# A change to a kernel

A Trainium2 kernel in Tile. Each change is traced through the code before it is run; then its result is given, and at the end why.

## The inputs

The reference program's inputs, by name, type and shape:

~~~text
x: float32 [6250, 256]
src: int32 [100000]
dst: int32 [100000]
edge_weight: float32 [100000]
L0_mix_Wqkv: float32 [768, 256]
L0_mix_bqkv: float32 [768]
L0_mix_Wproj: float32 [256, 256]
L0_mix_bproj: float32 [256]
L0_mix_temperature: float32 [1, 8, 1, 1]
L0_ffn_gate_w: float32 [256, 16]
L0_ffn_gate_b: float32 [16]
L0_ffn_w1: float32 [16, 256, 512]
L0_ffn_b1: float32 [16, 512]
L0_ffn_w2: float32 [16, 512, 256]
L0_ffn_b2: float32 [16, 256]
L0_ffn_gamma: float32 [256]
L0_ffn_beta: float32 [256]
~~~

## The kernel

This version passes the check below. Parts that the changes do not touch are left out, as marked.

~~~python
from contextlib import ExitStack
import concourse.bass as bass
import concourse.tile as tile
from concourse import mybir
from concourse.bass import ds
from concourse.masks import make_identity
from concourse._compat import with_exitstack
F32 = mybir.dt.float32
BF16 = mybir.dt.bfloat16
I32 = mybir.dt.int32
U32 = mybir.dt.uint32
AF = mybir.ActivationFunctionType
ALU = mybir.AluOpType
AX = mybir.AxisListType
PSUM = bass.MemoryType.PSUM
DRAM = bass.MemoryType.DRAM
P = 128
LN_EPS = 1e-5
NORM_EPS = 1e-12
GRP = 4
# ... lines 21 to 26 left out
def gps_kernel(ctx: ExitStack, tc: tile.TileContext, x, src, dst, ew, wqkvT, bqkv, wprojT, bproj,
               temp, gate_w, gate_b, wpack, b2, gamma, beta, out):
    nc = tc.nc
    N, C = x.shape
    H = temp.shape[1]
    D = C // H
    NE = gate_w.shape[1]
    ROW = wpack.shape[1]
    KC = C // P
    FF = next(f for f in range(P, 8192, P) if KC * f + (f // P) * C + f // P == ROW)
    NF = FF // P
    EP, EC = src.shape
    NT = (N + P - 1) // P
    CHM = n_chunks(2 * N, NE)
    SCALE = float(D) ** 0.25
    ND = D // 2 + 1
    NQ = ND * D
    FW = NQ + D + 1
    HH = P // D
    NF2 = H // HH
    FPC = P // D
    NJ = (ND - 1) // FPC
    MAIN = (ND - 1) * D
    TAIL = FW - MAIN
    KG0 = NF2 * TAIL
    HD = D // 2
    assert MAIN == 512 and NJ * FPC == ND - 1 and KG0 + NF2 * (P + 1) <= 512
    NS = EC // COLS
    HC = COLS // 2
    LIST = (SUB + 1) * P
    BROW = LIST + RUN
    NROW = 2 * NT * BROW + P * RUN
    assert EC == NS * COLS and NT <= 64 and EP < P and EP > 96 and N < 2 ** 13
    assert C == KC * P and HH * D == P and NF2 == KC and GRP * P == 512
    def rows_of(t):
        return min(P, N - t * P)
    groups = [list(range(g, min(g + GRP, NT))) for g in range(0, NT, GRP)]
    def rows_dma(eng, dram, sb, g, store):
        full = [t for t in g if rows_of(t) == P]
        if full:
            d = dram[full[0] * P:(full[-1] + 1) * P, :].rearrange("(t p) c -> p t c", p=P)
            s = sb[:, :len(full), :]
            eng.dma_start(d, s) if store else eng.dma_start(s, d)
        for t in g:
            r = rows_of(t)
            if r < P:
                d, s = dram[t * P:t * P + r, :], sb[:r, t - g[0], :]
                eng.dma_start(d, s) if store else eng.dma_start(s, d)
    const = ctx.enter_context(tc.tile_pool(name="const", bufs=1))
    dram = ctx.enter_context(tc.tile_pool(name="dram", bufs=1, space=DRAM))
    big = ctx.enter_context(tc.tile_pool(name="big", bufs=1))
# ... lines 78 to 85 stand in the diff
    acc = big.tile([P, NT, C], F32, name="acc")
    def early(o, dtype=F32):
        return acc.rearrange("p t c -> p (t c)")[:, o * EC:(o + 1) * EC].bitcast(dtype)
    srci, dstl, ewf, tmpi, lanf, dstf = (early(i, t) for i, t in enumerate((I32, I32, F32, I32, F32, F32)))
    nc.sync.dma_start(srci[:EP], src)
    nc.scalar.dma_start(dstl[:EP], dst)
    nc.scalar.dma_start(ewf[:EP], ew)
    ident = const.tile([P, P], F32, name="ident")
    make_identity(nc, ident)
    ones = const.tile([P, P], F32, name="ones")
    nc.vector.memset(ones, 1.0)
    before = const.tile([P, P], F32, name="before")
    nc.gpsimd.affine_select(out=before, in_=ones, pattern=[[1, P]], base=0, channel_multiplier=-1,
                            compare_op=ALU.is_gt, fill=0.0)
    iota = const.tile([P, P], F32, name="iota")
    nc.gpsimd.iota(iota, pattern=[[1, P]], base=0, channel_multiplier=0,
                   allow_small_or_imprecise_dtypes=True)
    pidx = const.tile([P, 1], F32, name="pidx")
    nc.gpsimd.iota(pidx, pattern=[[0, 1]], base=0, channel_multiplier=1,
                   allow_small_or_imprecise_dtypes=True)
    zeros = const.tile([P, 512], F32, name="zeros")
    nc.vector.memset(zeros, 0.0)
    wq = acc[:, NT - 2 * 3:, :].rearrange("p t c -> p (t c)").rearrange("p (k f) -> p k f", k=KC)
    bq = acc[:, NT - 3 * 3:NT - 2 * 3, :].rearrange("p t c -> p (t c)")
    nc.sync.dma_start(wq, wqkvT.rearrange("(k p) f -> p k f", p=P))
    wp = const.tile([P, KC, C], F32, name="wp")
    nc.sync.dma_start(wp, wprojT.rearrange("(k p) f -> p k f", p=P))
    gw = const.tile([P, KC, NE], F32, name="gw")
    nc.sync.dma_start(gw, gate_w.rearrange("(k p) f -> p k f", p=P))
    def row_bcast(v, n, name, t=None):
        if t is None:
            t = const.tile([P, n], F32, name=name)
        nc.sync.dma_start(t, bass.AP(tensor=v.tensor, offset=v.offset, ap=[[0, P], [1, n]]))
        return t
    row_bcast(bqkv, 3 * C, "bq", bq)
    bp = row_bcast(bproj, C, "bp")
    gb = row_bcast(gate_b, NE, "gb")
    gam = row_bcast(gamma, C, "gam")
    bet = row_bcast(beta, C, "bet")
    fac = const.tile([P, 2, H], F32, name="fac")
    nc.sync.dma_start(fac[:, 0], bass.AP(tensor=temp.tensor, offset=temp.offset, ap=[[0, P], [1, H]]))
    nc.vector.tensor_scalar(fac[:, 0], fac[:, 0], SCALE, None, op0=ALU.mult)
    nc.vector.memset(fac[:, 1], SCALE)
    eps = const.tile([P, 2, H], F32, name="eps")
    nc.vector.memset(eps[:, 0], NORM_EPS / SCALE)
    nc.vector.memset(eps[:, 1], NORM_EPS)
    NTE = NT + (-NT) % GRP
# ... lines 133 to 140 stand in the diff
    widx = const.tile([P, CHM], I32, name="widx")
    gidx = const.tile([P, CHM], I32, name="gidx")
    sidx = const.tile([P, CHM], I32, name="sidx")
    jidx = const.tile([P, CHL * WBUF], F32, name="jidx")
    nc.gpsimd.iota(jidx, pattern=[[1, CHL * WBUF]], base=0, channel_multiplier=0,
                   allow_small_or_imprecise_dtypes=True)
    jlane = const.tile([P, CHL, WBUF], F32, name="jlane")
    nc.gpsimd.iota(jlane, pattern=[[1, CHL], [0, WBUF]], base=0, channel_multiplier=0,
                   allow_small_or_imprecise_dtypes=True)
    pone = const.tile([P, 1], F32, name="pone")
    nc.vector.tensor_scalar(pone, pidx, 1.0, None, op0=ALU.add)
    cone = const.tile([P, 2 * NT], F32, name="cone")
    nc.gpsimd.iota(cone, pattern=[[1, 2 * NT]], base=1, channel_multiplier=0,
                   allow_small_or_imprecise_dtypes=True)
    assert P <= 256 and 2 * NT <= 256
# ... lines 156 to 162 stand in the diff
    onesb = const.tile([P, P], BF16, name="onesb")
    nc.vector.memset(onesb, 1.0)
    ctr = const.tile([P, D + D], F32, name="ctr")
    nc.vector.tensor_add(ctr[:, :D], ident[:, 0:D], ident[:, D:2 * D])
    nc.vector.tensor_add(ctr[:, :D], ctr[:, :D], ident[:, 2 * D:3 * D])
    nc.vector.tensor_add(ctr[:, :D], ctr[:, :D], ident[:, 3 * D:4 * D])
    nc.vector.tensor_copy(ctr[:, D:], ctr[:, :D])
    pair = const.tile([P, ND - 1, D], F32, name="pair")
    c0 = ctr[:, :]
    nc.vector.tensor_tensor(
        pair, bass.AP(tensor=c0.tensor, offset=c0.offset, ap=[c0.ap[0], [0, ND - 1], [1, D]]),
        bass.AP(tensor=c0.tensor, offset=c0.offset, ap=[c0.ap[0], [1, ND - 1], [1, D]]), op=ALU.add)
    nc.vector.tensor_copy(pair[:, 0, :], ctr[:, :D])
    pairf = pair.rearrange("p d i -> p (d i)")
    idv = ident.rearrange("p (h c) -> p h c", c=D)
    half = const.tile([P, HH, HD], F32, name="half")
    nc.vector.tensor_add(half, idv[:, :, :HD], idv[:, :, HD:])
    headof = const.tile([P, HH], F32, name="headof")
    nc.vector.tensor_reduce(headof, idv, AX.X, ALU.add)
    headof2 = const.tile([P, HH], F32, name="headof2")
    nc.vector.tensor_reduce(headof2, ident.rearrange("p (a h c) -> p h a c", h=HH, c=HD), AX.XY, ALU.add)
    blk1 = const.tile([P, HH, D], F32, name="blk1")
    nc.vector.tensor_copy(blk1, headof[:, :, None].to_broadcast([P, HH, D]))
    s4 = const.tile([P, 1], F32, name="s4")
    nc.vector.memset(s4, SCALE ** 4)
    qT = [hold[:, GRP * g:GRP * (g + 1), :].rearrange("p t c -> p (t c)")
          .rearrange("p (k n) -> p k n", k=KC) for g in range(len(groups))]
    wsq = const.tile([P, NF2, NJ, P], F32, name="wsq")
    wtl = const.tile([NF2 * HH * HD, NF2, P], F32, name="wtl")
    wlin = const.tile([P, NF2, P], F32, name="wlin")
    wden = const.tile([P, NF2, P], F32, name="wden")
    wcol = const.tile([P, 2, NF2], F32, name="wcol")
    def stats(mv, i, src_ap, r, pool):
        st = pool.tile([P, 6], F32, name="bst", bufs=3)
        nc.vector.bn_stats(st[:r], src_ap)
# ... lines 198 to 207 left out
        o = once[:r, h0:h0 + HH, :]
        nc.vector.tensor_tensor(
            bass.AP(tensor=f.tensor, offset=f.offset,
                    ap=[[f.ap[0][0], r], [FW, HH], [D, ND], [1, D]]),
            bass.AP(tensor=o.tensor, offset=o.offset,
                    ap=[o.ap[0], [o.ap[1][0], HH], [0, ND], [1, D]]),
            bass.AP(tensor=e.tensor, offset=e.offset,
                    ap=[e.ap[0], [e.ap[1][0], HH], [1, ND], [1, D]]),
            op=ALU.mult)
        nc.scalar.copy(f[:r, :, NQ:NQ + D], e[:, :, 0:D])
    nodes = ctx.enter_context(ExitStack())
    edge = nodes.enter_context(tc.tile_pool(name="edge", bufs=1))
    pgn = nodes.enter_context(tc.tile_pool(name="pgnn", bufs=1, space=PSUM))
    dsti = edge.tile([P, NT, SUB], I32, name="dsti")
    lane = edge.tile([P, NT, SUB], F32, name="lane")
    wedge = edge.tile([P, NT, SUB], F32, name="wedge")
    okf = edge.tile([P, 1], F32, name="okf")
    flag = edge.tile([1, 2], I32, name="flag")
    per = 2 * NROW // P
    assert NROW * 2 == per * P
    for e in es_d:
        v = e.rearrange("(p n) -> p n", p=P)
        for o in range(0, per, 2048):
            n = min(2048, per - o)
            z = bass.AP(tensor=zeros.tensor, offset=zeros.offset,
                        ap=[zeros.ap[0], [0, n // 512], [1, 512]]) if n % 512 == 0 else None
            if z is not None:
                nc.gpsimd.dma_start(v[:, o:o + n].rearrange("p (a b) -> p a b", b=512), z)
            else:
                for q in range(o, o + n, 512):
                    m = min(512, o + n - q)
                    nc.gpsimd.dma_start(v[:, q:q + m], zeros[:, :m])
    srt = ExitStack()
    sp = srt.enter_context(tc.tile_pool(name="sort", bufs=1))
# ... lines 242 to 252 stand in the diff
    nc.vector.tensor_copy(binf[:EP], tmpi[:EP])
    nc.vector.tensor_scalar(tmpi[:EP], srci[:EP], P - 1, None, op0=ALU.bitwise_and)
    nc.vector.tensor_copy(lanf[:EP], tmpi[:EP])
    nc.vector.tensor_copy(dstf[:EP], dstl[:EP])
    nc.vector.scalar_tensor_tensor(rec[:EP, :, 0], dstf[:EP], float(P), lanf[:EP], op0=ALU.mult,
                                   op1=ALU.add)
    nc.scalar.copy(rec[:EP, :, 1], ewf[:EP])
    rank = sp.tile([P, EC], F32, name="rank")
    pick = sp.tile([P, NS + 1], BF16, name="pick")
    isrow = sp.tile([P, 1], F32, name="isrow")
    nc.vector.tensor_scalar(isrow, pidx, float(EP), None, op0=ALU.is_equal)
    nc.vector.tensor_copy(pick, isrow.to_broadcast([P, NS + 1]))
    live = sp.tile([P, 1], F32, name="live")
    base = sp.tile([P, 1], F32, name="base")
    upper = sp.tile([P, 1], F32, name="upper")
    spare = sp.tile([P, 1], F32, name="spare")
    nc.vector.tensor_scalar(upper, pidx, 64.0, None, op0=ALU.is_ge)
    nc.vector.scalar_tensor_tensor(spare, upper, -64.0, pidx, op0=ALU.mult, op1=ALU.add)
    nc.vector.tensor_scalar(live, spare, float(NT), None, op0=ALU.is_lt)
    nc.vector.scalar_tensor_tensor(base, upper, float(NT), spare, op0=ALU.mult, op1=ALU.add)
    nc.vector.tensor_scalar(base, base, float(BROW), None, op0=ALU.mult)
    nc.vector.tensor_scalar(spare, pidx, float(RUN), float(2 * NT * BROW), op0=ALU.mult, op1=ALU.add)
    nc.vector.tensor_sub(base, base, spare)
    nc.vector.tensor_mul(base, base, live)
    nc.vector.tensor_add(base, base, spare)
    nc.vector.tensor_scalar(base, base, 2.0, None, op0=ALU.mult)
    nc.vector.tensor_scalar(live, live, -2.0, None, op0=ALU.mult)
    nc.vector.scalar_tensor_tensor(base, live, -float(LIST), base, op0=ALU.mult, op1=ALU.add)
    room = sp.tile([P, 1], F32, name="room")
    nc.vector.memset(room, float(LIST))
    OHB = 5
    ohs, ohfs, crows = [], [], []
    for i in range(OHB):
        ohs.append(sp.tile([P, COLS * NT + 16], BF16, name=f"oh{i}"))
# ... lines 287 to 291 left out
    nc.tensor.matmul(cum, ones, zeros, start=True, stop=False, skip_group_check=True)
    rks, crs, ros, runs, idxs = {}, {}, {}, {}, {}
    def hot(s):
        oh = ohs[s % OHB]
        nc.vector.tensor_tensor(
            oh[:EP, :COLS * NT].rearrange("p (c b) -> p c b", b=NT),
            iota[:EP, None, :NT].to_broadcast([EP, COLS, NT]),
# ... lines 299 to 317 left out
    def place(s):
        rk, oh = rks.pop(s), ohs[s % OHB]
# ... lines 320 to 325 left out
        nc.vector.tensor_tensor(ohr[:EP], iota[:EP, None, :RUN].to_broadcast([EP, COLS, RUN]),
# ... lines 327 to 332 left out
    def collect(s):
        cr, ohf = crs.pop(s), ohfs[s % OHB]
# ... lines 335 to 342 left out
    def evict(s):
        run = sp.tile([P, 2 * RUN], F32, name="run", bufs=4)
        nc.scalar.copy(run, ros.pop(s))
        idx = sp.tile([P, 1], I32, name="idx", bufs=4)
        left = sp.tile([P, 1], F32, name="left", bufs=4)
        nc.scalar.activation(left, cum[:, s:s + 1], AF.Relu, scale=-1.0, bias=room)
        nc.scalar.activation(idx, left, AF.Identity, scale=live, bias=base)
        runs[s], idxs[s] = run, idx
    def scatter(s):
        e = es_d[s % 2]
        nc.gpsimd.indirect_dma_start(
            out=e.rearrange("(n k) -> n k", k=2 * RUN),
            out_offset=bass.IndirectOffsetOnAxis(ap=idxs.pop(s), axis=1), in_=runs.pop(s), in_offset=None)
    lns = {}
    def norm_load(g):
        xg = sp.tile([P, GRP, C], F32, name="xl", bufs=3)
        rows_dma(nc.sync, x, xg, g, False)
        mv = sp.tile([P, GRP, 2], F32, name="mvl", bufs=3)
        if rows_of(g[-1]) < P:
            nc.vector.memset(mv, 1.0)
        lns[g[0]] = xg, mv
    def norm_stats(t):
        xg, mv = lns[t - t % GRP]
        stats(mv, t % GRP, xg[:rows_of(t), t % GRP, :], rows_of(t), sp)
    def norm_out(g):
        xg, mv = lns.pop(g[0])
        n = len(g)
        rows_dma(nc.sync, xb_d, xg, g, True)
        std = sp.tile([P, GRP], F32, name="std", bufs=2)
# ... lines 372 to 375 left out
        nc.vector.reciprocal(std[:, :n], std[:, :n])
        nb = sp.tile([P, GRP], F32, name="nb", bufs=2)
        nc.vector.scalar_tensor_tensor(nb[:, :n], mv[:, :n, 0], -1.0, std[:, :n], op0=ALU.mult,
                                       op1=ALU.mult)
        xo = sp.tile([P, GRP, C], F32, name="xo", bufs=2)
        for i, t in enumerate(g):
            yield
            r = rows_of(t)
            nc.scalar.activation(xo[:r, i, :], xg[:r, i, :], AF.Identity, scale=std[:r, i:i + 1],
# ... lines 385 to 387 left out
    def piece():
        while pieces:
# ... lines 390 to 392 left out
            except StopIteration:
                pieces.pop(0)
    with tc.manual_schedule():
        norm_load(groups[0])
        for s in range(NS + 5):
# ... lines 398 to 412 left out
            if s % 2 == 0 and s // 2 < NT:
                t = s // 2
                if t % GRP == 0 and t // GRP + 1 < len(groups):
                    norm_load(groups[t // GRP + 1])
                norm_stats(t)
                if t == groups[t // GRP][-1]:
                    pieces.append(norm_out(groups[t // GRP]))
# ... lines 420 to 436 left out
    def unpack(b0, n):
# ... lines 438 to 448 left out
        both = gp.tile([P, 7, SUB], I32, name="both", bufs=2)
        nc.vector.tensor_copy(both[:, :n], r[:, :, :, 0])
        nc.vector.tensor_scalar(dsti[:, s, :], both[:, :n], 7, None, op0=ALU.logical_shift_right)
        nc.vector.tensor_scalar(both[:, :n], both[:, :n], P - 1, None, op0=ALU.bitwise_and)
# ... lines 453 to 458 left out
    def fetch(j):
        b, o = divmod(j, SUB)
        m = gp.tile([P, C], F32, name="msg", bufs=10)
        nc.gpsimd.indirect_dma_start(
            out=m, out_offset=None, in_=xn_d,
            in_offset=bass.IndirectOffsetOnAxis(ap=dsti[:, b, o:o + 1], axis=0))
        s = gp.tile([P, P], F32, name="sel", bufs=10)
        nc.vector.tensor_scalar(s, iota, lane[:, b, o:o + 1], wedge[:, b, o:o + 1], op0=ALU.is_equal,
                                op1=ALU.mult)
        msgs[j] = m, s
    def seg(n, ahead=8):
        state["owed"] += n
        while state["owed"] > 0:
# ... lines 472 to 475 left out
            while state["f"] < min(j + ahead + 1, CHE):
                f = state["f"]
                if f % SUB == 0 and batches and batches[0][0] <= f // SUB + 2:
                    unpack(*batches.pop(0))
                fetch(f)
                state["f"] += 1
            m, s = msgs.pop(j)
# ... lines 483 to 487 left out
            if o == SUB - 1:
                r = rows_of(b)
                nc.scalar.copy(acc[:r, b, :], state["ps"][:r])
# ... lines 491 to 497 left out
    for b in range(NF2 + 1):
        nc.tensor.matmul(gram[:, b, :], ones, zeros[:, :512], start=True, stop=False,
# ... lines 500 to 507 left out
    def qkv_load(g):
        xa = work.tile([P, GRP, C], F32, name="xa", bufs=2)
        rows_dma(nc.sync, xn_d, xa, g, False)
        xas[g[0]] = xa
    def turn_x(t):
        r, i = rows_of(t), t % GRP
        if i == 0 and t + GRP < NT:
            qkv_load(groups[t // GRP + 1])
        xTs[t] = transposed(work, pgw, xas[t - i][:r, i, :], r, "xT", "tp")
    def qkv(t):
        r, xT = rows_of(t), xTs.pop(t)
# ... lines 519 to 525 left out
    def biased(t):
        r, o = rows_of(t), qkvs.pop(t)
# ... lines 528 to 533 left out
    def norms(t):
        r, sq = rows_of(t), nrms[t]
# ... lines 536 to 538 left out
    def scaled(t):
        r, nrm, qk = rows_of(t), nrms.pop(t), qks.pop(t)
        nc.vector.tensor_tensor(nrm[:r], nrm[:r], eps[:r].rearrange("p a h -> p (a h)"), op=ALU.max)
        nc.vector.reciprocal(nrm[:r], nrm[:r])
        nc.vector.tensor_mul(nrm[:r], nrm[:r], fac[:r].rearrange("p a h -> p (a h)"))
        ext = work.tile([P, H, D + D // 2], F32, name="ext")
        nc.vector.tensor_mul(ext[:r, :, :D], qk[:r, H:, :], nrm[:r, H:, None].to_broadcast([r, H, D]))
        once = pgw.tile([P, H, D], F32, name="once")
        nc.scalar.copy(once[:r], ext[:r, :, :D])
        nc.scalar.copy(ext[:r, :, D:], ext[:r, :, :D // 2])
        exts[t] = ext, once
        nc.scalar.copy(kns[t % 2][:r, :, :P].rearrange("p f (h d) -> p f h d", d=D),
                       ext[:r, :, :D].rearrange("p (f h) d -> p f h d", f=NF2))
        qn = qns[t] = work.tile([P, H, D], F32, name="qn")
        nc.vector.tensor_mul(qn[:r], qk[:r, :H, :], nrm[:r, :H, None].to_broadcast([r, H, D]))
    def turn_q(t):
        r, gi, i, qn = rows_of(t), t // GRP, t % GRP, qns.pop(t)
# ... lines 556 to 560 left out
    def products(t, hf):
        features(fts[hf], exts[t][1], exts[t][0], hf * HH, rows_of(t))
    def totals(t, hf):
        r, last, vt, f = rows_of(t), t == NT - 1, vts[t], fts[hf]
# ... lines 565 to 573 left out
    def gram_tile(t):
# ... lines 575 to 588 left out
        if t + 1 < NT:
            scaled(t + 1)
# ... lines 591 to 594 left out
    with tc.manual_schedule():
        qkv_load(groups[0])
# ... lines 597 to 602 left out
        scaled(0)
        turn_q(0)
        for t in range(NT):
            if t % 3 == 1 and t // 3 < NE:
                e = t // 3
                nc.sync.dma_start(wp_d[e * P:(e + 1) * P, :ROW], wpack[e * P:(e + 1) * P, :])
                nc.sync.dma_start(wp_d[e * P:(e + 1) * P, ROW:],
# ... lines 610 to 614 left out
    with tc.If(fv > 0):
        with tc.tile_pool(name="all", bufs=1) as ap_, tc.tile_pool(name="all_p", bufs=1, space=PSUM) as app:
            s0 = ap_.tile([P, EC], I32, name="s0")
            d0 = ap_.tile([P, EC], I32, name="d0")
# ... lines 619 to 626 left out
            icol = ap_.tile([P, COLS], I32, name="icol")
            with tc.For_i(0, NT, 1) as fb:
                nc.sync.dma_start(fsum, xb_d[ds(fb * P, P), :])
                with tc.For_i(0, EC, COLS) as fc:
# ... lines 631 to 634 left out
                    for k in range(COLS):
                        fm = ap_.tile([P, C], F32, name="fm", bufs=2)
                        nc.gpsimd.indirect_dma_start(
                            out=fm[:EP], out_offset=None, in_=xn_d,
                            in_offset=bass.IndirectOffsetOnAxis(ap=icol[:EP, k:k + 1], axis=0))
                        fs = ap_.tile([P, P], F32, name="fs", bufs=2)
                        nc.vector.tensor_scalar(fs[:EP], iota[:EP], fcol[:EP, 0, k:k + 1],
# ... lines 642 to 648 left out
    with tc.If(lv > 0):
        with tc.tile_pool(name="last", bufs=1) as lp_, tc.tile_pool(name="last_p", bufs=1, space=PSUM) as lpp_:
            with tc.For_i(0, NT, 1) as fb:
# ... lines 652 to 654 left out
                for i, e in enumerate(es_d):
# ... lines 656 to 661 left out
                li = lp_.tile([P, 3], I32, name="li")
                nc.vector.tensor_copy(li[:, 0:1], lr[:, 0:1])
                nc.vector.tensor_scalar(li[:, 1:2], li[:, 0:1], 7, None, op0=ALU.logical_shift_right)
                nc.vector.tensor_scalar(li[:, 2:3], li[:, 0:1], P - 1, None, op0=ALU.bitwise_and)
# ... lines 666 to 669 left out
                nc.gpsimd.indirect_dma_start(
                    out=lm, out_offset=None, in_=xn_d,
                    in_offset=bass.IndirectOffsetOnAxis(ap=li[:, 1:2], axis=0))
                ls_ = lp_.tile([P, P], F32, name="ls_")
                nc.vector.tensor_scalar(ls_, iota, lf[:, 0:1], lf[:, 1:2], op0=ALU.is_equal, op1=ALU.mult)
# ... lines 675 to 683 left out
    with tc.tile_pool(name="pw", bufs=2, space=PSUM) as pw:
# ... lines 685 to 738 left out
    def base_load(gi):
        if gi < len(groups):
            xg = work.tile([P, GRP, C], F32, name="xg", bufs=2)
            g = groups[gi]
# ... lines 743 to 749 left out
    def start_group(gi):
        g = groups[gi]
        w = sum(rows_of(t) for t in g)
        ps = pb.tile([P, 512], F32, name="fp", bufs=4)
# ... lines 754 to 756 left out
        return dict(gi=gi, g=g, w=w, q=qT[gi], tail=square(ps, w), qf={}, rec={}, y={},
                    oT=work.tile([P, KC, 512], F32, name="oT"))
    def sums_of(G, hf, j):
        w, out = G["w"], []
        for h in range(HH):
            ps = pb.tile([P, 512], F32, name="fp", bufs=4)
# ... lines 763 to 789 left out
    def inverse(G, hf):
# ... lines 791 to 796 left out
        for c in range(0, w, P):
            nc.vector.reciprocal(t[:, c:min(c + P, w)], t[:, c:min(c + P, w)])
    def project(G, i):
        t = G["g"][i]
        r, xg = rows_of(t), xbs[G["gi"]]
# ... lines 802 to 808 left out
        if i == 0:
            G["mv"] = work.tile([P, GRP, 2], F32, name="mv")
            if rows_of(G["g"][-1]) < P:
                nc.vector.memset(G["mv"], 1.0)
        nc.vector.tensor_add(hold[:r, t, :], hold[:r, t, :], acc[:r, t, :])
# ... lines 814 to 816 left out
    def los(t, n):
        t0 = groups[-1][0]
        rows = acc[:, t:t + n, :] if t < t0 else lolast[:, t - t0:t - t0 + n, :]
        return rows.rearrange("p t c -> p (t c)").bitcast(BF16).rearrange("p (c f l) -> p c f l", f=2, l=P)
    due = []
    def split():
        if not due:
            return
        g, rank_, m = due.pop(0)
        ri = work.tile([P, 2, 2 * GRP], I32, name="ri", bufs=1)
# ... lines 827 to 829 left out
        nc.vector.tensor_scalar(ri[:, 1, :m], ri[:, 0, :m], P - 1, None, op0=ALU.bitwise_and)
        lf = work.tile([P, 2 * GRP], F32, name="lf", bufs=1)
        nc.vector.tensor_copy(lf[:, :m], ri[:, 1, :m])
        o = los(g[0], len(g))
        nc.vector.tensor_tensor(o[:, :, 0, :], iota[:, None, :].to_broadcast([P, m, P]),
                                lf[:, :m, None].to_broadcast([P, m, P]), op=ALU.is_equal)
        nc.vector.tensor_tensor(o[:, :, 1, :], o[:, :, 0, :],
                                cone[:, 2 * g[0]:2 * g[0] + m, None].to_broadcast([P, m, P]), op=ALU.mult)
        nc.vector.tensor_scalar(o[:, :, 0, :], o[:, :, 0, :], pone, None, op0=ALU.mult)
    def gate(G):
        g, n, mv = G["g"], len(G["g"]), G["mv"]
        rstd = work.tile([P, GRP], F32, name="rstd")
        nc.vector.tensor_scalar(rstd[:, :n], mv[:, :n, 1], LN_EPS, None, op0=ALU.add)
        nc.scalar.activation(rstd[:, :n], rstd[:, :n], AF.Sqrt)
        yield
        nc.vector.reciprocal(rstd[:, :n], rstd[:, :n])
        nb = work.tile([P, GRP], F32, name="nb")
        nc.vector.scalar_tensor_tensor(nb[:, :n], mv[:, :n, 0], -1.0, rstd[:, :n], op0=ALU.mult,
                                       op1=ALU.mult)
        i8 = work.tile([P, GRP, 8], U32, name="i8")
        def normed(i):
            r, t = rows_of(g[i]), g[i]
            nc.scalar.activation(acc[:r, t, :], hold[:r, t, :], AF.Identity, scale=rstd[:r, i:i + 1],
                                 bias=nb[:r, i:i + 1])
        yield
        normed(0)
        for i, t in enumerate(g):
            r = rows_of(t)
            yield
            tp = pb.tile([P, KC, P], F32, name="tp", tag="gt")
            for k in range(KC):
                nc.tensor.transpose(tp[:, k, :r], acc[:r, t, k * P:(k + 1) * P], ident[:r, :r])
            xT = work.tile([P, KC, P], F32, name="xT", bufs=1)
            nc.scalar.copy(xT[:, :, :r], tp[:, :, :r])
            if i + 1 < n:
                normed(i + 1)
# ... lines 866 to 875 stand in the diff
                nc.tensor.matmul(lg[:r], xT[:, k, :r], gw[:, k, :], start=k == 0, stop=k == KC - 1)
            ls = work.tile([P, NE], F32, name="ls")
            nc.vector.tensor_add(ls[:r], lg[:r], gb[:r])
# ... lines 879 to 885 stand in the diff
            if a < b:
                r = rows_of(g[b - 1])
                nc.vector.tensor_copy(i2[:r, a:b, :], i8[:r, a:b, 0:2])
                nc.vector.tensor_tensor(
                    ohall[:r, g[a]:g[b - 1] + 1, :, :],
                    iota[:r, None, None, :NE].to_broadcast([r, b - a, 2, NE]),
                    i2[:r, a:b, :, None].to_broadcast([r, b - a, 2, NE]), op=ALU.is_equal)
        yield
        rk = pb.tile([P, 2 * GRP + 1, NE], F32, name="rk", tag="gt")
        oh = ohall.rearrange("p t k e -> p (t k) e")[:, 2 * g[0]:, :]
        m = 2 * n
        nc.tensor.matmul(rk[:, :m + 1, :], beforeb, oh[:, 0:m + 1, :], start=True, stop=False,
                         skip_group_check=True)
        for k in range(1, m + 1):
            nc.tensor.matmul(rk[:, k:m + 1, :], onesb, oh[:, 0:m + 1 - k, :], start=False, stop=k == m,
                             skip_group_check=True)
        rt = work.tile([P, 2 * GRP + 1, NE], F32, name="rt", bufs=1)
        yield
        tot = const.tile([P, NE], F32, name=f"tot{len(tots)}")
        nc.vector.tensor_tensor(rt[:, :m + 1, :], rk[:, :m + 1, :],
                                tots[-1][:, None, :].to_broadcast([P, m + 1, NE]), op=ALU.add)
        nc.vector.tensor_copy(tot, rt[:, m, :])
        tots.append(tot)
        nc.vector.tensor_tensor(rt[:, :m, :], rt[:, :m, :], oh[:, :m, :], op=ALU.mult)
        rank_ = rankm[:, g[0]:g[-1] + 1, :].rearrange("p t k -> p (t k)")
        nc.vector.tensor_reduce(rank_, rt[:, :m, :], AX.X, ALU.add)
        due.append((g, rank_, m))
    gates = []
    def tick():
        while gates:
            try:
                next(gates[0])
                return True
            except StopIteration:
                gates.pop(0)
        return False
    with tc.manual_schedule():
        base_load(0)
        prev = last = None
        for gi in range(len(groups)):
            G = start_group(gi)
            for hf in range(NF2):
                for j in range(NJ):
# ... lines 929 to 938 left out
                    if prev and 0 <= i < len(prev["g"]):
                        project(prev, i)
                        if i == len(prev["g"]) - 1:
                            gates.append(gate(prev))
                            xbs.pop(prev["gi"])
# ... lines 944 to 963 left out
    wts = [wtp.tile([P, WROW], F32, name=f"wt{b}") for b in range(WBUF)]
    def weights(j):
        nc.gpsimd.indirect_dma_start(
            out=wts[j % WBUF], out_offset=None, in_=wp_d,
            in_offset=bass.IndirectOffsetOnAxis(ap=widx[:, j:j + 1], axis=0),
            bounds_check=NE * P - 1, oob_is_err=False)
    with tc.tile_pool(name="list", bufs=1) as lp, tc.tile_pool(name="list_p", bufs=1, space=PSUM) as lpp, \
            tc.manual_schedule():
        nci = lp.tile([P, NE], I32, name="nci")
        nc.vector.tensor_scalar(nci, tots[-1], float(P - 1), None, op0=ALU.add)
        nc.vector.tensor_scalar(nci, nci, 7, None, op0=ALU.logical_shift_right)
        nchunk = lp.tile([P, NE], F32, name="nchunk")
        nc.vector.tensor_copy(nchunk, nci)
        cend = lp.tile([P, NE], F32, name="cend")
        nc.vector.tensor_tensor_scan(cend, nchunk, zeros[:, :NE], 0.0, op0=ALU.add, op1=ALU.add)
        base = lp.tile([P, NE], F32, name="base")
        nc.vector.tensor_sub(base, cend, nchunk)
        baseb = lp.tile([P, NE], BF16, name="baseb")
        nc.vector.tensor_scalar(baseb, base, 2.0, None, op0=ALU.add)
        ob = lp.tile([P, NTP, NE], BF16, name="ob")
        nc.vector.tensor_tensor(ob, ohall[:, :NT].rearrange("p t k e -> p (t k) e"),
                                baseb[:, None, :].to_broadcast([P, NTP, NE]), op=ALU.mult)
        hif = lp.tile([P, NTP], F32, name="hif")
        nc.vector.tensor_reduce(hif, ob, AX.X, ALU.add)
        nc.vector.scalar_tensor_tensor(hif, hif, -2.0, rankhi, op0=ALU.add, op1=ALU.add)
        held = lp.tile([P, CHL * WBUF], F32, name="held")
        nc.vector.tensor_scalar(held, jidx, cend[:, NE - 1:NE], None, op0=ALU.is_lt)
        lanes = lp.tile([P, 3, WBUF], F32, name="lanes")
        nc.vector.tensor_reduce(lanes[:, 0], held.rearrange("p (i l) -> p l i", l=WBUF), AX.X, ALU.add)
        nc.vector.tensor_tensor_scan(lanes[:, 1], lanes[:, 0], zeros[:, :WBUF], 0.0, op0=ALU.add, op1=ALU.add)
        nc.vector.tensor_sub(lanes[:, 2], lanes[:, 1], lanes[:, 0])
        cidx = lp.tile([P, CHL, WBUF], F32, name="cidx")
        nc.vector.tensor_tensor(cidx, jlane, lanes[:, 2][:, None, :].to_broadcast([P, CHL, WBUF]), op=ALU.add)
        cidx = cidx.rearrange("p i l -> p (i l)")
        full = lp.tile([P, CHL * WBUF], F32, name="full")
        nc.vector.scalar_tensor_tensor(full, cidx, 1.0, held, op0=ALU.add, op1=ALU.mult)
        nc.vector.tensor_scalar(full, full, -1.0, None, op0=ALU.add)
        pls = [lpp.tile([P, CHM], F32, name=f"pl{i}") for i in range(2)]
        BAT = 14
        for c0 in range(0, NTP, BAT):
            w = min(BAT, NTP - c0)
            hi1 = lp.tile([P, BAT, CHM], BF16, name="hi1", bufs=2)
            nc.vector.tensor_tensor(hi1[:, :w], full[:, None, :CHM].to_broadcast([P, w, CHM]),
                                    hif[:, c0:c0 + w, None].to_broadcast([P, w, CHM]), op=ALU.is_equal)
            for c in range(c0, c0 + w):
                o = los(c // 2, 1)[:, c % 2]
                for i in range(2):
                    nc.tensor.matmul(pls[i], o[:, i, :], hi1[:, c - c0, :], start=c == 0, stop=c == NTP - 1)
            if c0 == 0:
                ends = lp.tile([P, NE + 1], F32, name="ends")
                nc.vector.tensor_mul(ends[:NE, :NE], cend[:NE], ident[:NE, :NE])
                nc.vector.tensor_reduce(ends[:NE, NE:], ends[:NE, :NE], AX.X, ALU.add)
                ge = lp.tile([P, CHM], F32, name="ge")
                nc.vector.tensor_scalar(ge[:NE], cidx[:NE, :CHM], ends[:NE, NE:], None, op0=ALU.is_ge)
                pe = lpp.tile([P, CHM], F32, name="pe")
                nc.tensor.matmul(pe, ones[:NE, :], ge[:NE], start=True, stop=True)
                ef = lp.tile([P, CHM], F32, name="ef")
                nc.vector.tensor_scalar(ef, pe, float(NE - 1), float(P), op0=ALU.min, op1=ALU.mult)
                nc.vector.tensor_scalar(widx, ef, pidx, None, op0=ALU.add)
                same = lp.tile([P, CHM], F32, name="same")
                nc.vector.tensor_tensor(same[:, WBUF:], ef[:, WBUF:], ef[:, :CHM - WBUF], op=ALU.is_equal)
                nc.vector.scalar_tensor_tensor(same[:, WBUF:], same[:, WBUF:], float(NE * P), ef[:, WBUF:],
                                               op0=ALU.mult, op1=ALU.add)
                nc.vector.tensor_scalar(widx[:, WBUF:], same[:, WBUF:], pidx, None, op0=ALU.add)
                for j in range(WBUF - 1):
                    weights(j)
        ent = lp.tile([P, 2, CHM], F32, name="ent")
# ... lines 1031 to 1040 stand in the diff
        B1 = W2 + NF * C
# ... lines 1042 to 1048 stand in the diff
        def turn(j, k):
            if k == 0:
                xTs[j] = pm.tile([P, KC, P], F32, name="tp"), mp.tile([P, KC, P], F32, name="xcT")
            ps, t = xTs[j]
            nc.tensor.transpose(ps[:, k, :], xcs[j][:, k * P:(k + 1) * P], ident)
            if k == KC - 1:
                nc.scalar.copy(t, ps)
        def hidden(j, f):
            wt, xT = wts[j % WBUF], xTs[j][1]
            if f == 0:
                hTs[j] = mp.tile([P, NF, P], F32, name="hT", bufs=2)
            ph = pm.tile([P, P], F32, name="ph", bufs=4)
            for k in range(KC):
                nc.tensor.matmul(ph, wt[:, k * FF + f * P:k * FF + (f + 1) * P], xT[:, k, :], start=k == 0,
                                 stop=k == KC - 1)
            nc.scalar.activation(hTs[j][:, f, :], ph, AF.Relu, bias=wt[:, B1 + f:B1 + f + 1])
# ... lines 1065 to 1091 stand in the diff
                    hidden(j, f)
                if j + 1 < CHM and f < KC:
                    turn(j + 1, f)
                lag, part = divmod(f + NF // 2, NF)
                if 0 <= j - 1 + lag < CHM:
                    result(j - 1 + lag, part)
                if f == 0 and j + AHEAD < CHM:
                    tokens(j + AHEAD)
                if f == NF // 2 - 1:
                    if j + WBUF - 1 < CHM:
                        weights(j + WBUF - 1)
                    if j:
                        back(j - 1)
            if j % 2 == 0 and j // 2 < NT:
                r, t = rows_of(j // 2), j // 2
# ... lines 1107 to 1139 stand in the diff
            rstd = fp.tile([P, GRP], F32, name="rstd", bufs=3)
            nc.vector.tensor_scalar(rstd[:, :n], mv[:, :n, 1], LN_EPS, None, op0=ALU.add)
            nc.scalar.activation(rstd[:, :n], rstd[:, :n], AF.Sqrt)
            outs[gi] = z, mv, rstd
        def normed(gi):
            g, (z, mv, rstd) = groups[gi], outs[gi]
            n = len(g)
            nc.vector.reciprocal(rstd[:, :n], rstd[:, :n])
            nb = fp.tile([P, GRP], F32, name="nb", bufs=3)
            nc.vector.scalar_tensor_tensor(nb[:, :n], mv[:, :n, 0], -1.0, rstd[:, :n], op0=ALU.mult,
                                           op1=ALU.mult)
            for i, t in enumerate(g):
                r = rows_of(t)
                nc.scalar.activation(z[:r, i, :], z[:r, i, :], AF.Identity, scale=rstd[:r, i:i + 1],
                                     bias=nb[:r, i:i + 1])
                nc.gpsimd.tensor_tensor(z[:r, i, :], z[:r, i, :], gam[:r], op=ALU.mult)
        def finish(gi):
            g, z = groups[gi], outs.pop(gi)[0]
            n, r = len(g), rows_of(g[-1])
            for a, b, r in [(0, n, P)] if r == P else [(0, n - 1, P), (n - 1, n, r)]:
# ... lines 1160 to 1179 stand in the diff
def kernel(x, src, dst, edge_weight, L0_mix_Wqkv, L0_mix_bqkv, L0_mix_Wproj, L0_mix_bproj,
           L0_mix_temperature, L0_ffn_gate_w, L0_ffn_gate_b, L0_ffn_w1, L0_ffn_b1, L0_ffn_w2,
           L0_ffn_b2, L0_ffn_gamma, L0_ffn_beta):
    import numpy as np
    import concourse.bacc as bacc
    from concourse.bass_utils import run_bass_kernel_spmd
    a = {k: np.asarray(v) for k, v in dict(
        x=x, src=src, dst=dst, ew=edge_weight, wqkv=L0_mix_Wqkv, bqkv=L0_mix_bqkv,
        wproj=L0_mix_Wproj, bproj=L0_mix_bproj, temp=L0_mix_temperature, gate_w=L0_ffn_gate_w,
        gate_b=L0_ffn_gate_b, w1=L0_ffn_w1, b1=L0_ffn_b1, w2=L0_ffn_w2, b2=L0_ffn_b2,
        gamma=L0_ffn_gamma, beta=L0_ffn_beta).items()}
    e, c, f = a["w1"].shape
    es = _edge_shape(a["src"].size)
    wpack = np.concatenate([
        a["w1"].reshape(e, c // P, P, f).transpose(0, 2, 1, 3).reshape(e * P, -1),
        a["w2"].reshape(e, f // P, P, c).transpose(0, 2, 1, 3).reshape(e * P, -1),
        a["b1"].reshape(e, f // P, P).transpose(0, 2, 1).reshape(e * P, -1)], axis=1)
    ins = [
        ("x", a["x"]), ("src", a["src"].reshape(es)), ("dst", a["dst"].reshape(es)),
        ("ew", a["ew"].reshape(es)), ("wqkvT", a["wqkv"].T), ("bqkv", a["bqkv"][None]),
        ("wprojT", a["wproj"].T), ("bproj", a["bproj"][None]), ("temp", a["temp"].reshape(1, -1)),
        ("gate_w", a["gate_w"]), ("gate_b", a["gate_b"][None]), ("wpack", wpack), ("b2", a["b2"]),
        ("gamma", a["gamma"][None]), ("beta", a["beta"][None])]
    nc = bacc.Bacc("TRN2", target_bir_lowering=False, num_devices=1)
    arrays, args = {}, []
    for name, v in ins:
        v = np.ascontiguousarray(v)
        arrays[f"in_{name}"] = v
        args.append(nc.dram_tensor(f"in_{name}", v.shape, mybir.dt.from_np(v.dtype),
                                   kind="ExternalInput").ap())
    args.append(nc.dram_tensor("out_0", a["x"].shape, F32, kind="ExternalOutput").ap())
    with tile.TileContext(nc) as tc:
        gps_kernel(tc, *args)
    r = run_bass_kernel_spmd(nc, [arrays], core_ids=[0])
    return r.results[0]["out_0"]
~~~

## The check

Each version is built for the chip and then run in the instruction-level simulator with its race detector on. The run must end, and the outputs must be finite and agree with the reference within bounds. A version can fail by a data race, a semaphore race, a deadlock, NaN or inf, wrong values, a read of memory that it has not written, or a refusal by the build. The simulator fills memory that was never written with NaN and refuses most reads of bytes that still belong to an earlier tile. Tile gives a tile its slot at its first write; tiles of one tag take their slots in the order in which the code first writes them, while other ready work may be reordered; a deadlock over slots is found when the kernel is built.

## Change 1, to the kernel above

~~~diff
--- before.py
+++ after.py
@@ -78,8 +78,9 @@
     xn_d = dram.tile([N, C], F32, name="xn_d")
     xb_d = dram.tile([NT * P, C], F32, name="xb_d")
     es_d = [dram.tile([2 * NROW], F32, name=f"es{i}_d") for i in range(2)]
-    ln_d = dram.tile([1 + NT * P, C], F32, name="ln_d")
-    ys_d = dram.tile([1 + 2 * NT * P + P, C], F32, name="ys_d")
+    LROW = C + 1
+    ln_d = dram.tile([1 + NT * P, LROW], F32, name="ln_d")
+    ys_d = dram.tile([1 + NT * P + P, C], F32, name="ys_d")
     WROW = ROW + C
     wp_d = dram.tile([NE * P, WROW], F32, name="wp_d")
     hold = big.tile([P, GRP * len(groups), C], F32, name="hold")
@@ -133,8 +134,8 @@
     ohall = const.tile([P, NTE, 2, NE], BF16, name="ohall")
     nc.gpsimd.memset(ohall, 0.0)
     rankm = const.tile([P, NT, 2], F32, name="rankm")
-    top = const.tile([P, NT, 2], F32, name="top")
-    nc.vector.memset(top, 0.0)
+    gap = const.tile([P, NT], F32, name="gap")
+    odd = const.tile([P, CHM], F32, name="odd")
     WBUF = 6
     CHL = (CHM + WBUF - 1) // WBUF
     assert WBUF < CHM <= 512
@@ -156,7 +157,7 @@
     rankhi = const.tile([P, 2 * NT], F32, name="rankhi")
     lolast = const.tile([P, len(groups[-1]), C], F32, name="lolast")
     spill = const.tile([P, 1], F32, name="spill")
-    nc.gpsimd.iota(spill, pattern=[[0, 1]], base=1 + 2 * NT * P, channel_multiplier=1,
+    nc.gpsimd.iota(spill, pattern=[[0, 1]], base=1 + NT * P, channel_multiplier=1,
                    allow_small_or_imprecise_dtypes=True)
     beforeb = const.tile([P, P], BF16, name="beforeb")
     nc.vector.tensor_copy(beforeb, before)
@@ -242,11 +243,12 @@
     spp = srt.enter_context(tc.tile_pool(name="sort_p", bufs=1, space=PSUM))
     if rows_of(NT - 1) < P:
         nc.sync.dma_start(xb_d[N:NT * P, :], zeros[:NT * P - N, :C])
-    nc.sync.dma_start(ln_d[0:1, :], zeros[:1, :C])
+    nc.sync.dma_start(ln_d[0:1, :], zeros[:1, :LROW])
+    nc.sync.dma_start(ys_d[1 + NT * P:, :], zeros[:, :C])
     if rows_of(NT - 1) < P:
         r0 = rows_of(NT - 1)
         nc.sync.dma_start(ln_d[1:, :].rearrange("(p t) c -> p t c", t=NT)[r0:, NT - 1, :],
-                          zeros[:P - r0, :C])
+                          zeros[:P - r0, :LROW])
     binf = sp.tile([P, EC], F32, name="binf")
     rec = sp.tile([P, EC, 2], F32, name="rec")
     nc.vector.tensor_scalar(tmpi[:EP], srci[:EP], 7, None, op0=ALU.logical_shift_right)
@@ -866,10 +868,12 @@
             if i == 0:
                 split()
             if i == n - 1:
-                rows = ln_d[1:, :].rearrange("(p t) c -> p t c", t=NT)
-                for p0, p1, a, b in [(0, P, 0, n)] if r == P else [(0, P, 0, n - 1), (0, r, n - 1, n)]:
-                    if a < b:
-                        nc.sync.dma_start(rows[p0:p1, g[a]:g[b - 1] + 1, :], acc[p0:p1, g[a]:g[b - 1] + 1, :])
+                for d in (ln_d, ys_d):
+                    rows = d[1:1 + NT * P, :].rearrange("(p t) c -> p t c", t=NT)
+                    for p0, p1, a, b in [(0, P, 0, n)] if r == P else [(0, P, 0, n - 1), (0, r, n - 1, n)]:
+                        if a < b:
+                            nc.sync.dma_start(rows[p0:p1, g[a]:g[b - 1] + 1, :C],
+                                              acc[p0:p1, g[a]:g[b - 1] + 1, :])
             yield
             lg = pb.tile([P, NE], F32, name="lg", tag="gt")
             for k in range(KC):
@@ -879,7 +883,11 @@
             m8 = work.tile([P, 8], F32, name="m8")
             nc.vector.max(m8[:r], ls[:r])
             nc.vector.max_index(i8[:r, i, :], m8[:r], ls[:r])
-            nc.vector.tensor_copy(top[:r, t, :], m8[:r, 0:2])
+            nc.vector.tensor_sub(gap[:r, t:t + 1], m8[:r, 1:2], m8[:r, 0:1])
+        gaps = ln_d[1:1 + NT * P, :].rearrange("(p t) c -> p t c", t=NT)
+        for p1, a, b in [(P, 0, n)] if r == P else [(P, 0, n - 1), (r, n - 1, n)]:
+            if a < b:
+                nc.sync.dma_start(gaps[:p1, g[a]:g[b - 1] + 1, C:C + 1], gap[:p1, g[a]:g[b - 1] + 1, None])
         yield
         i2 = work.tile([P, GRP, 2], F32, name="i2")
         for a, b in [(0, n)] if rows_of(g[-1]) == P else [(0, n - 1), (n - 1, n)]:
@@ -1031,10 +1039,14 @@
         nc.vector.tensor_scalar(ent[:, 0], pls[0], float(2 * NT), -float(2 * NT), op0=ALU.mult, op1=ALU.add)
         nc.vector.tensor_tensor(ent[:, 1], pls[1], ent[:, 0], op=ALU.add)
         nc.vector.tensor_scalar(gidx, ent[:, 1], 0.0, 1.0, op0=ALU.max, op1=ALU.add)
+        even = lp.tile([P, CHM], I32, name="even")
+        nc.vector.tensor_scalar(even, gidx, 1, None, op0=ALU.bitwise_and)
         nc.vector.tensor_scalar(gidx, gidx, 1, None, op0=ALU.logical_shift_right)
         none = lp.tile([P, CHM], F32, name="none")
         nc.vector.tensor_scalar(none, ent[:, 1], 0.0, spill, op0=ALU.is_lt, op1=ALU.mult)
-        nc.vector.scalar_tensor_tensor(sidx, ent[:, 1], 0.0, none, op0=ALU.max, op1=ALU.add)
+        nc.vector.tensor_copy(ent[:, 0], gidx)
+        nc.vector.tensor_tensor(sidx, ent[:, 0], none, op=ALU.add)
+        nc.vector.tensor_copy(odd, even)
     with tc.tile_pool(name="moe", bufs=3) as mp, tc.tile_pool(name="pm", bufs=2, space=PSUM) as pm, \
             tc.manual_schedule():
         W2 = KC * FF
@@ -1042,7 +1054,7 @@
         xcs, xTs, hTs, ycs = {}, {}, {}, {}
         AHEAD = 8
         def tokens(j):
-            xcs[j] = mp.tile([P, C], F32, name="xc", bufs=AHEAD + 4)
+            xcs[j] = mp.tile([P, LROW], F32, name="xc", bufs=AHEAD + 3)
             nc.gpsimd.indirect_dma_start(
                 out=xcs[j], out_offset=None, in_=ln_d,
                 in_offset=bass.IndirectOffsetOnAxis(ap=gidx[:, j:j + 1], axis=0))
@@ -1065,27 +1077,30 @@
         def result(j, f):
             wt, hT = wts[j % WBUF], hTs[j]
             if f == 0:
-                ycs[j] = pm.tile([P, C], F32, name="py"), mp.tile([P, C], F32, name="yc", bufs=4)
-                nc.vector.tensor_add(xcs[j], xcs[j], wt[:, ROW:])
-            py, yc = ycs[j]
+                yc = mp.tile([P, C], F32, name="yc", bufs=3)
+                sh = mp.tile([P, 4], F32, name="sh", bufs=2)
+                d = xcs.pop(j)[:, C:C + 1]
+                nc.scalar.activation(sh[:, 0:1], d, AF.Exp)
+                nc.scalar.activation(sh[:, 1:2], d, AF.Exp, scale=odd[:, j:j + 1])
+                nc.vector.tensor_scalar(sh[:, 2:3], sh[:, 0:1], 1.0, None, op0=ALU.add)
+                nc.vector.reciprocal(sh[:, 2:3], sh[:, 2:3])
+                nc.vector.tensor_mul(sh[:, 3:4], sh[:, 2:3], sh[:, 1:2])
+                nc.vector.tensor_scalar(yc, wt[:, ROW:], sh[:, 3:4], None, op0=ALU.mult)
+                ycs[j] = pm.tile([P, C], F32, name="py"), yc, sh
+            py, yc, sh = ycs[j]
             nc.tensor.matmul(py, hT[:, f, :], wt[:, W2 + f * C:W2 + (f + 1) * C], start=f == 0,
                              stop=f == NF - 1)
             if f == NF - 1:
-                nc.vector.tensor_add(yc, py, xcs.pop(j))
+                nc.vector.scalar_tensor_tensor(yc, py, sh[:, 3:4], yc, op0=ALU.mult, op1=ALU.add)
                 xTs.pop(j), hTs.pop(j)
         def back(j):
             nc.gpsimd.indirect_dma_start(
                 out=ys_d, out_offset=bass.IndirectOffsetOnAxis(ap=sidx[:, j:j + 1], axis=0),
-                in_=ycs.pop(j)[1], in_offset=None)
+                in_=ycs.pop(j)[1], in_offset=None, compute_op=ALU.add)
         for j in range(AHEAD):
             tokens(j)
         for k in range(KC):
             turn(0, k)
-        nc.vector.tensor_sub(top[:, :, 1], top[:, :, 1], top[:, :, 0])
-        nc.scalar.activation(top[:, :, 1], top[:, :, 1], AF.Exp)
-        nc.vector.tensor_scalar(top[:, :, 0], top[:, :, 1], 1.0, None, op0=ALU.add)
-        nc.vector.reciprocal(top[:, :, 0], top[:, :, 0])
-        nc.vector.tensor_mul(top[:, :, 1], top[:, :, 1], top[:, :, 0])
         for j in range(CHM + 1):
             for f in range(NF):
                 if j < CHM:
@@ -1107,33 +1122,25 @@
                 nc.vector.tensor_add(hold[:r, t, :], hold[:r, t, :], bet[:r])
     wtx.close()
     with tc.tile_pool(name="fin", bufs=2) as fp, tc.manual_schedule():
-        ys = ys_d[1:1 + 2 * NT * P, :].rearrange("(p t k) c -> p t k c", t=NT, k=2)
+        ys = ys_d[1:1 + NT * P, :].rearrange("(p t) c -> p t c", t=NT)
         loads, outs = {}, {}
         def load(gi):
             g = groups[gi]
-            y = loads[gi] = fp.tile([P, GRP, 2, C], F32, name="y2", bufs=4)
+            y = loads[gi] = fp.tile([P, GRP, C], F32, name="y2", bufs=8)
             for i, t in enumerate(g):
                 if rows_of(t) < P:
                     nc.sync.dma_start(y[:rows_of(t), i], ys[:rows_of(t), t])
             full = [t for t in g if rows_of(t) == P]
             if full:
                 nc.sync.dma_start(y[:, :len(full)], ys[:, full[0]:full[-1] + 1])
-        def scaled(gi):
-            y = loads[gi]
-            for i, t in enumerate(groups[gi]):
-                r = rows_of(t)
-                nc.scalar.mul(y[:r, i, 0, :], y[:r, i, 0, :], top[:r, t, 0:1])
         def combine(gi):
-            g, y = groups[gi], loads.pop(gi)
+            g, z = groups[gi], loads.pop(gi)
             n = len(g)
-            z = fp.tile([P, GRP, C], F32, name="z", bufs=6)
             mv = fp.tile([P, GRP, 2], F32, name="mv", bufs=3)
             if rows_of(g[-1]) < P:
                 nc.vector.memset(mv, 1.0)
             for i, t in enumerate(g):
                 r = rows_of(t)
-                nc.vector.scalar_tensor_tensor(z[:r, i, :], y[:r, i, 1, :], top[:r, t, 1:2], y[:r, i, 0, :],
-                                               op0=ALU.mult, op1=ALU.add)
                 stats(mv, i, z[:r, i, :], r, fp)
                 if i == 0 and gi - 1 in outs:
                     normed(gi - 1)
@@ -1160,20 +1167,17 @@
                 if a < b:
                     nc.vector.tensor_add(z[:r, a:b, :], z[:r, a:b, :], hold[:r, g[a]:g[b - 1] + 1, :])
             rows_dma(nc.sync, out, z, g, True)
-        for gi in range(3):
+        for gi in range(5):
             load(gi)
-        scaled(0)
         for gi in range(len(groups) + 2):
-            if gi + 1 < len(groups):
-                scaled(gi + 1)
             if gi < len(groups):
                 combine(gi)
-                if gi + 3 < len(groups):
-                    load(gi + 3)
             elif gi - 1 in outs and gi == len(groups):
                 normed(gi - 1)
             if gi >= 2:
                 finish(gi - 2)
+            if gi + 5 < len(groups):
+                load(gi + 5)
 def _edge_shape(n):
     p = next(p for p in range(P, 0, -1) if n % p == 0)
     return p, n // p
~~~

### Trace

1. Hunks in order.
   - DRAM: `ln_d` rows widen to `LROW = C + 1`. `ys_d` shrinks to `1 + NT * P + P` rows.
   - Constants: `top` goes, and `gap` [P, NT] and `odd` [P, CHM] come. The `spill` base becomes `1 + NT * P`.
   - Zero fills: row 0 and the padded rows of `ln_d` at `LROW` width, and the spill rows of `ys_d`.
   - Gate: normed rows go to both DRAM tiles. `gap` goes to column C of `ln_d`.
   - List: `even` and `odd` are added, and `sidx` is formed from the shifted `gidx`.
   - MoE: `xc` has 11 bufs of LROW. `yc` has 3, new `sh` has 2, and the scatter gets `compute_op=ALU.add`.
   - Final: tag `y2` is [P, GRP, C] with 8 bufs. `z` and `scaled` go, and loads run 5 ahead.

2. Shapes. `MAIN == 512` means D*D/2 = 512, so D = 32, ND = 17, FW = 544 + 33 = 577 and TAIL = 65. `KG0 + NF2 * (P + 1) <= 512` gives NF2*194 <= 512, so NF2 <= 2 and C <= 256. LROW is then at most 257, so `zeros[:1, :LROW]` fits the 512 columns. `ys_d[1 + NT * P:, :]` has exactly P rows, matching `zeros[:, :C]`. The `zeros` memset stands before these DMAs.

3. Is every `ln_d` byte a gather can touch written?
   - Row 0 is filled at full LROW.
   - Real rows get `:C` from `acc` and column C from `gap`.
   - For a short last tile, the pieces (P, 0, n-1) and (r, n-1, n) cover partitions below r. The `zeros[:P - r0, :LROW]` fill covers the rest, column C included.
   - `r` at the `gaps` lines is the last trip's value, `rows_of(g[n-1])`, as the split requires. The intervening loops bind p0, p1, a, b and d only.
   - `gap[:r, t:t + 1]` is written by `tensor_sub` for every t before the DMA.

   No hole appears. The `None` slice gives [p1, n, 1] against [p1, n, 1]: 4-byte descriptors, at most 512 of them and far below 65,535. They are slow but addressed correctly.

4. Index algebra. The scalar `pone` = p+1 and `cone` = 2t+k+1. So `ent[:, 1]` = p*2NT + 2t + k + 1 for a filled slot. `gidx` first holds ent+1 = p*2NT + 2t + k + 2.
   - `even` takes bit 0, which is k, before the shift. Both are I32, so the bitwise operand is legal.
   - After the shift, `gidx` = p*NT + t + 1. With p = 0, t = 0, k = 1: 3 >> 1 = 1 and the bit is 1. With p = 127, t = NT-1, k = 0: 128*NT, the last row of `ln_d`.
   - For an empty slot, the max gives 0, plus 1 is 1, and 1 >> 1 = 0: the zero row of `ln_d`.
   - `sidx` = gidx + none. Empty gives 0 + spill = 1 + NT*P + p, inside the tensor. Filled gives the token row.

   Values stay below 2^14, exact in fp32. `ent[:, 0]` is overwritten only after `ent[:, 1]` has consumed it, and `none` reads `ent[:, 1]`. The mapping is consistent.

5. Does the arithmetic match the old combine? Formerly each expert row held x + b2 + ffn, and the two were weighted by 1/(1+e) and e/(1+e) with e = exp(gap). These sum to 1, so x appears once. Now `ys_d` starts at x, and each scatter adds w*(ffn + b2). In `sh`, column 0 is exp(d), column 1 is exp(odd*d), which is 1 for k = 0 and e for k = 1, column 2 is 1/(1+e), and column 3 is their product. The result is identical apart from rounding. d is at most 0 because `m8` is sorted, so exp cannot overflow; empty slots use d = 0.

6. Can an accumulate hit an unwritten or repeated row? The Trainium skill's DMA page warns that repeated indices in one accumulating scatter lose addends. A chunk serves one expert; a token's two `max_index` entries name different experts, so it appears at most once per chunk. Spill rows differ by partition. Token rows were written by the gate loop over `(ln_d, ys_d)`, and spill rows by the zero fill. Row 0 of `ys_d` is unwritten, yet no `sidx` is 0 by step 4. Padded token rows stay unwritten, and `ohall` holds zero for them from its memset, so none is listed.

7. Two accumulates on one token row in different chunks: ordered? The same page says an accumulate reads its destination and writes it later, so queue order alone is insufficient; the earlier DMA's semaphore must be waited on. `back(j)` names the same DRAM tile `ys_d` every time. Tile tracks write-after-write on tiles and generates the semaphore wait, also inside a manual schedule, which prints no semaphores of its own. The initial sync-queue stores and the final `ys` loads name the same tile, so they are ordered alike. The place where this closes is the `out=ys_d` operand.

8. Slots and deadlock, taking even NF. Trip j issues `tokens(j + 8)` at f = 0 and `result(j, 0)` at f = NF/2. The final `result(j - 1, NF - 1)` comes at f = NF/2 - 1, followed by `weights(j + 5)` and `back(j - 1)`.
   - `xc`: the last reader of j is now the Exp pair in trip j. At trip j, chunks j to j+8 are live: 9 of 11. All `turn(j, k)` calls came in trip j-1.
   - `yc`: j is written in trip j and scattered in trip j+1. Slot reuse at j+3 waits for `back(j)`, issued two trips earlier.
   - `sh`: last read in trip j+1 at f = NF/2 - 1; its slot is next written in trip j+2.

   GpSimd's wait for the previous scatter needs only DMA completion. In `weights(j + 5)`, slot (j-1)%6 has its last reader, the final matmul of j-1, issued already. First trip: no `back`. Last trip, j = CHM: the final results, then `back(CHM - 1)`. No cycle forms.

9. Operands. `scalar_tensor_tensor(yc, py, sh[:, 3:4], yc)` has one PSUM tensor and one SBUF tensor, within the VectorE rule; in-place at identical addresses. `activation(..., scale=odd[:, j:j + 1])` uses a [P, 1] pointer. The accumulating DMA is issued from GpSimd, where the skill's DMA page places accumulation. `transpose` reads only columns below C of `xc`.

10. Do the `ys_d` stores of `acc` collide with `los`? `split` overwrites `acc` only for groups in `due`, appended at the end of that group's gate, after the stores. Tile orders that write after the DMA read.

11. Final phase. `load(gi + 5)` takes slot (gi-3)%8, whose group was finished in trip gi-1. Loads 0 to 4 precede the loop, presupposing five groups or more. `normed` and `finish` work in place with the same `:r` limits. Bytes fall from 32C + 24C words to 32C. MoE loses about 1 KiB of `yc` and some of `xc`; const and list growth is a few CHM words.

12. Removed name `top`: no printed use remains. Omitted lines cannot be checked.

13. Weighing: no fault is established. The riskiest access is the read-modify-write of `ys_d` across chunks, closed by the shared tile `ys_d` in `back` and Tile's dependency wait. Lesser doubts are the builder's view of the 4-byte strided store and the simulator's handling of the accumulate. A pass is forecast.

Verdict before the run: it passes the check (chance of passing: 80 in 100).

### Result

The version passed the check.

## Why change 1 passed

A near version produced NaN or inf:

~~~text
NonfiniteError: ln_d_67 has 384 nan elements, 1.153846153846154% of the runs that the gather moves
~~~

From that version to this one:

~~~diff
--- before.py
+++ after.py
@@ -79,5 +79,5 @@
     xb_d = dram.tile([NT * P, C], F32, name="xb_d")
     es_d = [dram.tile([2 * NROW], F32, name=f"es{i}_d") for i in range(2)]
-    LROW = C + 4
+    LROW = C + 1
     ln_d = dram.tile([1 + NT * P, LROW], F32, name="ln_d")
     ys_d = dram.tile([1 + NT * P + P, C], F32, name="ys_d")
~~~

The easiest break was the wider `ln_d` row. `tokens` gathers it whole (`out=xcs[j]`, a `[P, LROW]` tile), so every column of a listed row must have a writer. `LROW = C + 1` keeps this right. A token row gets columns below C from the stores ending `:C]`, and column C from the store into `C:C + 1`. Row 0, used by empty slots, and the padded rows are zeroed at the full `:LROW` width.

The near version differs only in `LROW = C + 4`. Those two stores then leave the last three columns of each token row unwritten. The message fits: 384 = 128 × 3, and 384 / 0.01153846 = 33280 = 128 × 260, so C = 256 and one gather brought 128 token rows with three NaN columns each. No row 0 was among them, because that row is zeroed at full width.

The printed readers of `xc` take only columns below C (`transpose`) and `[:, C:C + 1]`. So the extra columns are never used in arithmetic; the refusal falls on the gather's source. The rule is the check's: memory never written holds NaN, and the message counts what the gather moves.

The accumulating scatter was the other risk. It stays ordered through the single tile `ys_d`, and the passing run raised no race.

The trace in hindsight. The forecast was right. Step 3 decided it: it asked whether every `ln_d` byte that a gather can touch is written, and closed that with the `:C` stores, column C from `gap`, and the zero fills. That is exactly where the near version fails. No step of it fails in its conclusion; step 3 has one slip, since the intervening loops also bind `k`, which leaves `r` as it says. Recounted: C = 256 agrees with the bound in step 2, nine of eleven `xc` slots are live, and 127·2NT + 2(NT − 1) + 2 halves to 128·NT. The pass settles, for the simulator, the doubts left in step 13 about the 4-byte strided store and the accumulate; for the chip both are not run. Step 7 rested on Tile's tracking of `ys_d`. Steps 11 and 12 left the group count and the omitted lines open.

To carry over. When a DRAM row is widened to carry an extra value and is later gathered whole, check that the stores together write every column of every row the indices can reach, even columns that no instruction uses.
